# A change to a kernel

A Trainium2 kernel in raw Bass. Each change is traced through the code before it is run; then its result is given, and at the end why.

## The inputs

From the reference program:

~~~python
kernel_name = 'mk_perceiver_d1_seqx_r2_819b60'
~~~

The reference program's inputs, by name, type and shape:

~~~text
x: float32 [4, 128, 2048]
pos_BxS: int32 [4, 128]
ctx_1024: float32 [4, 2048, 512]
L0_xattn_attn_read_w: float32 [512, 3, 4]
L0_xattn_attn_read_g: float32 [1536]
L0_xattn_attn_read_b: float32 [1536]
L0_xattn_qkv_w: float32 [3, 512, 512]
L0_xattn_attn_wod_w: float32 [520, 512]
L0_xattn_attn_wab_w: float32 [112, 512]
L0_xattn_attn_wab_b: float32 [112]
L0_xattn_attn_du_w: float32 [512, 8]
L0_xattn_attn_du_b: float32 [512]
L0_xattn_mlp_read_w: float32 [512, 2, 4]
L0_xattn_mlp_read_g: float32 [1024]
L0_xattn_mlp_read_b: float32 [1024]
L0_xattn_mlp_wod_w: float32 [520, 2048]
L0_xattn_mlp_wab_w: float32 [112, 2048]
L0_xattn_mlp_wab_b: float32 [112]
L0_xattn_mlp_du_w: float32 [512, 8]
L0_xattn_mlp_du_b: float32 [512]
L0_attn_scales_q: float32 [16, 4096]
L0_attn_scales_k: float32 [16, 1024]
L0_attn_scales_v: float32 [16, 1024]
L0_attn_scales_o: float32 [32, 2048]
L0_attn_qw_q: int32 [2048, 4096]
L0_attn_qw_k: int32 [2048, 1024]
L0_attn_qw_v: int32 [2048, 1024]
L0_attn_qw_o: int32 [4096, 2048]
L0_ffn_base_w: float32 [2048, 2048]
L0_ffn_base_b: float32 [2048]
L0_ffn_A: float32 [64, 2048]
L0_ffn_B: float32 [16, 2048, 64]
L0_ffn_router_w: float32 [16, 2048]
~~~

## The kernel

This version passes the check below. Parts that the changes do not touch are left out, as marked.

~~~python
import numpy as np
import concourse.bass as bass
from concourse import mybir
from contextlib import ExitStack
F32 = mybir.dt.float32
F32R = mybir.dt.float32r
I32 = mybir.dt.int32
ALU = mybir.AluOpType
ACT = mybir.ActivationFunctionType
AXX = mybir.AxisListType.X
P = 128
B = 4
D = 2048
TOK = B * P
NT = 512
# ... lines 16 to 22 left out
    def __init__(self, eng, sem, base=0):
        self.eng, self.sem, self.base, self.n = eng, sem, base, 0
# ... lines 25 to 40 left out
    def sem(self, name):
        self.sems.append(self.nc.alloc_semaphore(name=self.prefix + name))
        return self.sems[-1]
# ... lines 44 to 52 left out
class Turned:
# ... lines 54 to 64 left out
    def turn(self, eng, banks, b):
        for g in range(4):
# ... lines 67 to 70 left out
            for c in range(4):
                last = eng.transpose(bank[:, c * P:(c + 1) * P],
                                     self.rows[b % len(self.rows)][:, (4 * g + c) * P:(4 * g + c + 1) * P], self.ident[:, :])
            last.then_inc(self.turned, 1)
# ... lines 75 to 101 left out
class Norm(Turned):
# ... lines 103 to 114 left out
    def pool(self, eng):
        eng.memset(self.nhalf[:, :], -0.5).then_inc(self.rstd_steps, 1)
        for b in range(B):
            one = slice(b, b + 1)
            eng.wait_ge(self.var_done, b + 1)
            eng.tensor_scalar(self.veps[:, one], self.mv[:, b, 1:2], EPS, None, ALU.add).then_inc(self.rstd_steps, 1)
            eng.wait_ge(self.rstd_steps, 2 * b + 2)
            eng.tensor_tensor(self.rstd[:, one], self.veps[:, one], self.nhalf[:, :], ALU.pow).then_inc(self.rstd_steps, 1)
    def moments(self, eng, b):
        for c in range(4):
            last = eng.bn_stats(self.stats[:, b, c, :], self.R[:, b, c * NT:(c + 1) * NT])
        last.then_inc(self.stats_done, 1)
# ... lines 127 to 176 left out
class Stream:
# ... lines 178 to 213 left out
    def dequantise(self, eng, r, t):
# ... lines 215 to 218 left out
        eng.scalar_tensor_tensor(out=self.w(t), in0=self.raw[g][:, t % GROUP, :], scalar=-ZERO,
                                 in1=self.scale[g % SCALE_SLOTS][:, t % GROUP * NT:(t % GROUP + 1) * NT],
                                 op0=ALU.add, op1=ALU.mult).then_inc(self.scaled, 1)
# ... lines 222 to 251 left out
    def product_features(self, eng, r, t, xh, xl, banks, first, last, free=None):
        eng.wait_ge(self.lo_done, r * ROUND + t + 1)
        wh, wl = self.WH[t % PART_SLOTS], self.WL[t % PART_SLOTS]
        for j, bank in enumerate(banks):
# ... lines 256 to 260 left out
            mm = eng.matmul(bank[:, :], wl[:, c], xh, start=False, stop=last)
        mm.then_inc(self.used, 1)
    def product_tokens(self, eng, r, t, xh, xl, banks, first, last, free=None):
        eng.wait_ge(self.lo_done, r * ROUND + t + 1)
        wh, wl = self.WH[t % PART_SLOTS], self.WL[t % PART_SLOTS]
        for b, bank in enumerate(banks):
# ... lines 267 to 271 left out
            mm = eng.matmul(bank[:, :], xl[:, c], wh[:, :], start=False, stop=last)
        mm.then_inc(self.used, 1)
def grouped_query_attention(nc, R, ident, wstream, scales, rope, causal):
# ... lines 275 to 283 left out
    with ExitStack() as ctx:
        s = Scope(nc, ctx, "g_")
        banks = s.banks()
# ... lines 287 to 296 left out
        S = s.sb("S", [P, B, P])
        E = s.sb("E", [P, B, P])
# ... lines 299 to 323 left out
        LAST = STEPS - 1
# ... lines 325 to 344 left out
        def _(pool):
            norm.pool(pool)
            def rope_add(h, dst):
                pool.wait_ge(rope_multiplied, h + 1)
                j = dst[1] % 2
                pool.tensor_tensor(dst[0], dst[0], turn[j][:, :], ALU.add).then_inc(rope_done, 1)
# ... lines 351 to 356 left out
        def _(dve):
# ... lines 358 to 369 left out
            def mask_max(i, j):
# ... lines 371 to 374 left out
                dve.scalar_tensor_tensor(out=S[:, :, :], in0=banks[4][:, :].rearrange("p (b k) -> p b k", b=B),
                                         scalar=SCALE, in1=bc(mask[:, :]), op0=ALU.mult, op1=ALU.add)\
# ... lines 377 to 390 left out
            def add_output(r, i, o, n, b):
                dve.wait_ge(st.used, tile_end(r, o + REP * n + REP - 1))
                out = R[:, b, n * NT:(n + 1) * NT]
                dve.tensor_tensor(out, output_banks(i, n)[b][:, :], out, ALU.add).then_inc(read_out, 1)
# ... lines 395 to 402 left out
            def outputs(r, i, o):
                last = isinstance(i, int) and i == LAST
                for t in range(O_TILES):
                    n = t // REP - 1
                    if last and n >= 0 and t % REP == 0:
# ... lines 408 to 412 left out
                    if not last and n >= 0 and t % REP < 2:
                        for b in (t % REP * 2, t % REP * 2 + 1):
                            add_output(r, i, o, n, b)
                    if last and t >= REP:
# ... lines 417 to 419 left out
                if last:
# ... lines 421 to 455 left out
        def _(act):
            def stage_values(i):
                act.activation(Vcur[:, :, :], V[:, :, bass.ds(i * P, P)], ACT.Copy).then_inc(v_staged, 1)
            def exponent(i, j):
# ... lines 460 to 463 left out
                for b in range(B):
                    last = act.activation(E[:, b, :], S[:, b, :], ACT.Exp, bias=nmax[j % 2][:, b:b + 1],
                                          accum_out=rsum[j % 2][:, b:b + 1])
                last.then_inc(exp_done, 1)
# ... lines 468 to 600 left out
XH_ = 512
C = 4
# ... lines 603 to 605 left out
PIECE = 4
# ... lines 607 to 609 left out
class Read:
# ... lines 611 to 631 left out
    def sums(self, eng, banks, b):
        x, tok = self.turned_x, slice(b * P, (b + 1) * P)
        eng.wait_ge(self.w_loaded, 16)
        eng.wait_ge(x.hi_done, 2 * (b + 1))
        eng.wait_ge(x.lo_done, 2 * (b + 1))
        for t in range(KD // PIECE):
            if b:
                eng.wait_ge(self.y_read, 4 * (b - 1) + t + 1)
            for j in range(PIECE):
                w = slice(j * P, j * P + 32 * self.outs)
                mm = eng.matmul(banks[t][:, w], x.XT[:, PIECE * t + j, tok], self.W[:, t, w], start=True, stop=True)
            mm.then_inc(self.summed, 1)
    def read_sums(self, eng, banks, b):
        for t in range(KD // PIECE):
            eng.wait_ge(self.summed, 4 * b + t + 1)
            src = banks[t][:, :].rearrange("p (j o h) -> p j o h", j=PIECE, h=32)
            for o in range(self.outs):
                last = eng.activation(self.Y[:, b, o, t * P:(t + 1) * P].rearrange("p (j h) -> p j h", j=PIECE),
                                      src[:, :, o, :], ACT.Copy)
            last.then_inc(self.y_read, 1)
    def norm(self, eng, b):
        eng.wait_ge(self.y_read, 4 * (b + 1))
        for o in range(self.outs):
            last = eng.bn_stats(self.stats[:, b, o, :], self.Y[:, b, o, :])
        last.then_inc(self.stats_done, 1)
        eng.wait_ge(self.stats_done, b + 1)
        for o in range(self.outs):
            last = eng.bn_aggr(self.mv[:, b, o, :], self.stats[:, b, o, :])
        last.then_inc(self.var_done, 1)
        eng.wait_ge(self.var_done, b + 1)
        eng.wait_ge(self.rstd_steps, 2 * b + 3)
        for o in range(self.outs):
            eng.tensor_scalar(self.Y[:, b, o, :], self.Y[:, b, o, :], self.mv[:, b, o, 0:1], self.rstd[:, b, o:o + 1],
                              ALU.subtract, ALU.mult).then_inc(self.scaled, 1)
    def pool(self, eng):
        eng.memset(self.nhalf[:, :], -0.5).then_inc(self.rstd_steps, 1)
        for b in range(B):
            eng.wait_ge(self.var_done, b + 1)
            eng.tensor_scalar(self.veps[:, b, :], self.mv[:, b, :, 1], EPS, None, ALU.add).then_inc(self.rstd_steps, 1)
            eng.wait_ge(self.rstd_steps, 2 * b + 2)
            eng.tensor_tensor(self.rstd[:, b, :], self.veps[:, b, :], self.nhalf[:, :].broadcast_to([P, self.outs]),
                              ALU.pow).then_inc(self.rstd_steps, 1)
    def turn(self, eng, banks, n):
        o, c = n // 4, n % 4
        eng.wait_ge(self.scaled, (B - 1) * self.outs + o + 1)
        if n >= len(banks):
            eng.wait_ge(self.affine_done, n + 1 - len(banks))
        for b in range(B):
            mm = eng.transpose(banks[n % len(banks)][:, b * P:(b + 1) * P], self.Y[:, b, o, c * P:(c + 1) * P],
                               self.ident[:, :])
        mm.then_inc(self.turned, 1)
    def affine(self, eng, banks, n, first=1):
        eng.wait_ge(self.turned, max(n + 1, first))
        if n >= 2:
            eng.wait_ge(self.lo_done, n - 1)
        eng.activation(self.F[n % 2][:, :], banks[n % len(banks)][:, :], ACT.Identity, bias=self.beta[:, n:n + 1],
                       scale=self.gamma[:, n:n + 1]).then_inc(self.affine_done, 1)
        eng.wait_ge(self.affine_done, n + 1)
        eng.activation(self.YH[:, n, :], self.F[n % 2][:, :], ACT.Copy).then_inc(self.hi_done, 1)
    def low_part(self, eng, n):
        eng.wait_ge(self.hi_done, n + 1)
        eng.tensor_tensor(self.YL[:, n, :], self.F[n % 2][:, :], f32(self.YH[:, n, :]), ALU.subtract)\
           .then_inc(self.lo_done, 1)
class Write:
    def __init__(self, s, H, R, G, side, sideT, ident, side_bias, DU):
        self.H, self.R, self.G = H, R, G
        self.log = [g[:, 0, :] for g in G]
        self.side, self.sideT = side, sideT
        self.ident, self.side_bias, self.DU = ident, side_bias, DU
        self.decay = s.sb("decay", [P, B, RH * AC])
        self.spl = s.sb("decay_log", [P, B, RH * AC])
        self.cn = s.sb("coef", [P, B, RH * AC])
        self.biased = s.sem("w_side_biased")
        self.side_turned = s.sem("w_side_turned")
        self.side_done = s.sem("w_side")
        self.pre_done = s.sem("w_pre")
        self.abs_done = s.sem("w_abs")
        self.exp_done = s.sem("w_exp")
        self.decay_log = s.sem("w_decay_log")
        self.delta_log = s.sem("w_delta_log")
        self.delta_done = s.sem("w_delta")
        self.coef_steps = s.sem("w_coef_steps")
        self.coef_done = s.sem("w_coef")
        self.arg_done = s.sem("w_arg")
        self.skip_done = s.sem("w_skip")
        self.a_done = s.sem("w_a")
        self.folded = s.sem("w_folded")
        self.factors_done = s.sem("w_factors")
        self.multiplied = s.sem("w_multiplied")
    def turn_side(self, eng, dst, b):
        eng.wait_ge(self.biased, b + 1)
        eng.transpose(dst, self.sideT[:, b * P:(b + 1) * P], self.ident[:, :]).then_inc(self.side_turned, 1)
    def expand_delta(self, eng, dst, b):
        eng.wait_ge(self.biased, b + 1)
        eng.matmul(dst[:, :], self.sideT[0:9, b * P:(b + 1) * P], self.DU[0:9, :], start=True, stop=True)\
           .then_inc(self.pre_done, 1)
    def add_bias(self, eng, src, b):
        eng.activation(self.sideT[:, b * P:(b + 1) * P], src, ACT.Identity, bias=self.side_bias[:, 0:1])\
           .then_inc(self.biased, 1)
    def exponents(self, eng, pre, b):
        eng.wait_ge(self.side_done, b + 1)
        eng.activation(self.spl[:, b, :], self.side[:, b, SIDE_A:SIDE_B], ACT.Abs).then_inc(self.abs_done, 1)
        eng.wait_ge(self.pre_done, b + 1)
        eng.activation(self.log[b], pre[:, :], ACT.Abs).then_inc(self.abs_done, 1)
        eng.wait_ge(self.abs_done, 2 * b + 1)
        eng.activation(self.spl[:, b, :], self.spl[:, b, :], ACT.Exp, scale=-1.0).then_inc(self.exp_done, 1)
        eng.wait_ge(self.abs_done, 2 * b + 2)
        eng.activation(self.log[b], self.log[b], ACT.Exp, scale=-1.0).then_inc(self.exp_done, 1)
    def logs(self, eng, b):
        eng.wait_ge(self.exp_done, 2 * b + 1)
        eng.activation(self.spl[:, b, :], self.spl[:, b, :], ACT.Ln, bias=1.0).then_inc(self.decay_log, 1)
        eng.wait_ge(self.exp_done, 2 * b + 2)
        eng.activation(self.log[b], self.log[b], ACT.Ln, bias=1.0).then_inc(self.delta_log, 1)
    def decays(self, eng, b):
        eng.wait_ge(self.arg_done, b + 1)
        eng.activation(self.G[b][:, 0:AC, :], self.G[b][:, 0:AC, :], ACT.Exp, scale=-1.0).then_inc(self.a_done, 1)
    def per_group(self, x):
        return x.unsqueeze(1).broadcast_to([P, HS, RH])
    def of_channel(self, x, b, c):
        return self.per_group(x[:, b, :].rearrange("p (r c) -> p r c", c=AC)[:, :, c])
    def grouped(self, x):
        return x.rearrange("p (s r) -> p s r", r=RH)
    def arguments(self, eng, b):
        d = self.grouped(self.G[b][:, AC, :])
        eng.wait_ge(self.coef_done, b + 1)
        eng.wait_ge(self.delta_done, b + 1)
        for c in range(AC):
            last = eng.tensor_tensor(self.grouped(self.G[b][:, c, :]), d, self.of_channel(self.decay, b, c), ALU.mult)
        last.then_inc(self.arg_done, 1)
        eng.wait_ge(self.arg_done, b + 1)
        eng.tensor_tensor(d, d, self.per_group(self.side[:, b, SIDE_SKIP:SIDE_SKIP + RH]), ALU.mult)\
           .then_inc(self.skip_done, 1)
    def copy_turned(self, eng, src, b, turned):
        eng.wait_ge(self.side_turned, turned)
        eng.tensor_copy(self.side[:, b, :], src).then_inc(self.side_done, 1)
    def softplus(self, eng, pre, b):
        eng.wait_ge(self.side_done, b + 1)
        eng.wait_ge(self.decay_log, b + 1)
        eng.scalar_tensor_tensor(out=self.decay[:, b, :], in0=self.side[:, b, SIDE_A:SIDE_B], scalar=0.0,
                                 in1=self.spl[:, b, :], op0=ALU.max, op1=ALU.add).then_inc(self.coef_steps, 1)
        eng.wait_ge(self.delta_log, b + 1)
        eng.scalar_tensor_tensor(out=self.G[b][:, AC, :], in0=pre[:, :], scalar=0.0, in1=self.log[b],
                                 op0=ALU.max, op1=ALU.add).then_inc(self.delta_done, 1)
        eng.wait_ge(self.coef_steps, 3 * b + 1)
        eng.tensor_scalar(self.spl[:, b, :], self.decay[:, b, :], SSM_EPS, None, ALU.add).then_inc(self.coef_steps, 1)
        eng.wait_ge(self.coef_steps, 3 * b + 2)
        eng.reciprocal(self.cn[:, b, :], self.spl[:, b, :]).then_inc(self.coef_steps, 1)
        eng.wait_ge(self.coef_steps, 3 * b + 3)
        eng.scalar_tensor_tensor(out=self.cn[:, b, :], in0=self.cn[:, b, :], scalar=-1.0, in1=self.side[:, b, SIDE_B:P],
                                 op0=ALU.mult, op1=ALU.mult).then_inc(self.coef_done, 1)
    def channels(self, x, b):
        return x[:, b, :].rearrange("p (n c) -> p c n", c=C)
    def fold(self, eng, b):
        G = self.G[b]
        eng.wait_ge(self.a_done, b + 1)
        h = self.channels(self.H, b)[:, 0:AC, :]
        eng.tensor_tensor(h, h, G[:, 0:AC, :], ALU.mult).then_inc(self.folded, 1)
        eng.wait_ge(self.folded, b + 1)
        eng.wait_ge(self.coef_done, b + 1)
        for c in range(AC):
            last = eng.scalar_tensor_tensor(out=self.grouped(G[:, c, :]), in0=self.grouped(G[:, c, :]), scalar=-1.0,
                                            in1=self.of_channel(self.cn, b, c), op0=ALU.add, op1=ALU.mult)
        if self.R is not None:
            last = eng.tensor_tensor(self.R[:, b, :], self.R[:, b, :], self.H[:, b, :], ALU.add)
        last.then_inc(self.factors_done, 1)
    def multiply(self, eng, out, b):
        G = self.G[b]
        eng.wait_ge(self.skip_done, b + 1)
        eng.wait_ge(self.factors_done, b + 1)
        eng.tensor_tensor(G[:, :, :], G[:, :, :], out.unsqueeze(1).broadcast_to([P, C, XH_]), ALU.mult)\
           .then_inc(self.multiplied, 1)
    def add(self, eng, b):
        x = self.channels(self.H if self.R is None else self.R, b)
        eng.wait_ge(self.multiplied, b + 1)
        eng.tensor_tensor(x, x, self.G[b][:, :, :], ALU.add)
def xattn_attention(nc, R, H, ident, x, read_w, wstream, gamma_d, beta_d, pos_d, inv_d, causal, side_w_d, side_bias_d, du_d):
    NH = 16
    HD = XH_ // NH
    HALF = HD // 2
    OUTS = 3
    TILES = OUTS * 4 + 4
    SCALE = 1.0 / float(np.sqrt(HD))
    PROJ = 0
    OUT = PROJ + OUTS * 4
    TWO_PI = 2.0 * np.pi
    C1 = 6.28125
    C2 = float(np.round((TWO_PI - C1) * 2.0 ** 17) / 2.0 ** 17)
    C3 = float(np.float32(TWO_PI - C1 - C2))
    MAGIC = 1.5 * 2.0 ** 23
    LIMIT = 3.1415925
    with ExitStack() as ctx:
        s = Scope(nc, ctx, "a_")
        banks = s.banks()
        norm = CopiedNorm(s, R, ident, [H[:, b, :] for b in range(B)])
        st = Stream(s, TILES, wstream)
        YH = norm.XH[:, 0:12, :]
        YL = norm.XL[:, 0:12, :]
        QT = s.over("XH", 12, "QT", [P, 4, TOK])
        KT = s.over("XL", 12, "KT", [P, 4, TOK])
        PT = s.over("XH", 0, "PT", [P, NH, P])
        OH = norm.XH[:, 4:8, :]
        OL = norm.XL[:, 4:8, :]
        Y = s.sb("Y", [P, B, OUTS, XH_])
        q_tok = Y[:, :, 0, :]
        k_tok = Y[:, :, 1, :]
        V = Y[:, :, 2, :]
        S = s.sb("S", [P, NH, P])
        F = [s.sb(f"F{n}", [P, TOK]) for n in range(2)]
        gamma = s.sb("gamma", [P, 4 * OUTS])
        beta = s.sb("beta", [P, 4 * OUTS])
        read = Read(s, OUTS, norm, s.over("XL", 12, "read_w", [P, KD // PIECE, NT]), Y, YH, YL, F, gamma, beta, ident)
        posi = s.sb("pos", [P, B], I32)
        posf = s.sb("posf", [P, B])
        inv = s.sb("inv", [P, HALF])
        ang = s.sb("ang", [P, B, HALF])
        kk = s.sb("kk", [P, B, HALF])
        sc = s.sb("sincos", [P, 3, B, HALF])
        mask = s.sb("mask", [P, P])
        nmax = s.sb("nmax", [P, NH])
        rsum = s.sb("rsum", [P, NH])
        rinv = s.sb("rinv", [P, NH])
        side_bias = s.sb("side_bias", [P, 1])
        DU = s.sb("DU", [9, XH_])
        side_w = s.sb("side_w", [P, NT])
        OT = F[0]
        side_product_done = s.sem("side_product_done")
        out_done = s.sem("out_done")
        out_copied = s.sem("out_copied")
        write = Write(s, H, None, [s.over(x, row, f"G{n}", [P, C, XH_]) for n, (x, row) in
                                   enumerate((("XH", 8), ("XL", 0), ("XL", 8), ("XH", 0)))],
                      q_tok[:, 1, :].rearrange("p (b n) -> p b n", b=B), k_tok[:, 1, :], ident, side_bias, DU)
        out_tok = [q_tok[:, 0, :], k_tok[:, 0, :]]
        x_loaded = [s.sem(f"x_loaded{b}") for b in range(B)]
        small_loaded = s.sem("small_loaded")
        table_steps = s.sem("table_steps")
        sin_done = s.sem("sin_done")
        rope_mult = s.sem("rope_mult")
        rope_done = s.sem("rope_done")
        v_read = s.sem("v_read")
        qk_turned = s.sem("qk_turned")
        qk_copied = s.sem("qk_copied")
        scores_done = s.sem("scores_done")
        masked = s.sem("masked")
        max_done = s.sem("max_done")
        exp_done = s.sem("exp_done")
        prob_turned = s.sem("prob_turned")
        prob_copied = s.sem("prob_copied")
        pv_done = s.sem("pv_done")
        rinv_done = s.sem("rinv_done")
        normalised = s.sem("normalised")
        o_copied = s.sem("o_copied")
        o_high = s.sem("o_high")
        o_low = s.sem("o_low")
        block = ctx.enter_context(nc.Block())
        pieces4 = lambda ap: ap.rearrange("p (c t) -> p c t", c=4)
        @block.sync
        def _(sp):
            for b in range(2):
                sp.dma_start(R[:, b, :], x[b, :, :]).then_inc(x_loaded[b], 16)
            for dst, src in ((gamma[:, :], gamma_d), (beta[:, :], beta_d), (posi[:, :], pos_d), (inv[:, :], inv_d),
                             (mask[:, :], causal), (side_w[:, :], side_w_d), (side_bias[:, :], side_bias_d), (DU[:, :], du_d)):
                sp.dma_start(dst, src).then_inc(small_loaded, 16)
            read.load(sp, read_w)
            st.loads(sp)
        SMALL = 8 * 16
        @block.gpsimd
        def _(pool):
            norm.pool(pool)
            read.pool(pool)
            for n in range(2 * B):
# ... lines 902 to 911 stand in the diff
                dve.wait_ge(x_loaded[b], 16)
                norm.moments(dve, b)
            moments(0)
            moments(1)
            norm.scale(dve, 0)
            norm.copy(dve, banks[0:4], 0, 1)
            moments(2)
            norm.scale(dve, 1)
            norm.copy(dve, banks[0:4], 1, 1)
            moments(3)
            norm.scale(dve, 2)
            norm.scale(dve, 3)
            norm.copy(dve, banks[0:4], 2, 1)
            read.norm(dve, 0)
            norm.copy(dve, banks[0:4], 3, 1)
            for b in range(1, B):
                read.norm(dve, b)
            st.begin_vector(dve)
            for n in range(4 * OUTS):
                read.low_part(dve, n)
                if n == 3 or n == 7:
                    st.at_vector(dve, 0, PROJ + n // 4 * 2)
                    st.at_vector(dve, 0, PROJ + n // 4 * 2 + 1)
            link = Chain(dve, table_steps)
            dve.wait_ge(small_loaded, SMALL)
            link(dve.tensor_copy(posf[:, :], posi[:, :]))
            link(dve.tensor_tensor(ang[:, :, :], posf[:, :].unsqueeze(2).broadcast_to([P, B, HALF]),
                                   inv[:, :].unsqueeze(1).broadcast_to([P, B, HALF]), ALU.mult))
            link(dve.tensor_scalar(kk[:, :, :], ang[:, :, :], 1.0 / TWO_PI, MAGIC, ALU.mult, ALU.add))
            link(dve.tensor_scalar(kk[:, :, :], kk[:, :, :], MAGIC, None, ALU.subtract))
            for part in (C1, C2, C3):
                link(dve.scalar_tensor_tensor(out=ang[:, :, :], in0=kk[:, :, :], scalar=-part, in1=ang[:, :, :],
                                              op0=ALU.mult, op1=ALU.add))
            link(dve.tensor_scalar(sc[:, 1, :, :], ang[:, :, :], np.pi / 2, None, ALU.add))
            link(dve.tensor_scalar(kk[:, :, :], sc[:, 1, :, :], LIMIT, -TWO_PI, ALU.is_gt, ALU.mult))
            link(dve.tensor_tensor(sc[:, 1, :, :], sc[:, 1, :, :], kk[:, :, :], ALU.add))
            link(dve.tensor_copy(sc[:, 0, :, :], ang[:, :, :]))
            link(dve.tensor_scalar(sc[:, 0:2, :, :], sc[:, 0:2, :, :], LIMIT, -LIMIT, ALU.min, ALU.max))
            dve.wait_ge(sin_done, 1)
            link(dve.tensor_scalar(sc[:, 2, :, :], sc[:, 0, :, :], -1.0, None, ALU.mult))
            heads = lambda ap: ap.rearrange("p (h d) -> p h d", d=HALF)
            halves = lambda ap: ap.rearrange("p (h two d) -> p h two d", two=2, d=HALF)
            def rope(n):
                which, b = n // B, n % B
                bank, dst, turn = banks[4 * which + b], (q_tok, k_tok)[which][:, b, :], F[n % 2][:, :]
                dve.wait_ge(st.used, PROJ + 4 * (which + 1))
                if n < 2:
                    dve.wait_ge(read.lo_done, 11 + n)
                if n >= 2:
                    dve.wait_ge(rope_done, n - 1)
                dve.tensor_tensor(heads(dst), heads(bank[:, :]),
                                  sc[:, 1, b, :].unsqueeze(1).broadcast_to([P, 2 * NH, HALF]), ALU.mult)
                dve.tensor_tensor(halves(turn)[:, :, 0, :], halves(bank[:, :])[:, :, 1, :],
                                  sc[:, 2, b, :].unsqueeze(1).broadcast_to([P, NH, HALF]), ALU.mult)
                dve.tensor_tensor(halves(turn)[:, :, 1, :], halves(bank[:, :])[:, :, 0, :],
                                  sc[:, 0, b, :].unsqueeze(1).broadcast_to([P, NH, HALF]), ALU.mult)\
                   .then_inc(rope_mult, 1)
            for n in range(2 * B):
                st.at_vector(dve, 0, PROJ + 4 + n)
                rope(n)
            for t in range(PROJ + 12, OUT + 2):
                st.at_vector(dve, 0, t)
            def masked_scores(b, r):
                n = 4 * b + r + 1
                dve.wait_ge(scores_done, n)
                if b:
                    dve.wait_ge(prob_turned, n - 4)
                dve.scalar_tensor_tensor(
                    out=S[:, 4 * r:4 * r + 4, :], in0=banks[r][:, :].rearrange("p (c k) -> p c k", c=4),
                    scalar=SCALE, in1=mask[:, :].unsqueeze(1).broadcast_to([P, 4, P]), op0=ALU.mult, op1=ALU.add)\
                   .then_inc(masked, 1)
                dve.wait_ge(masked, n)
                dve.tensor_reduce(nmax[:, 4 * r:4 * r + 4], S[:, 4 * r:4 * r + 4, :], AXX, ALU.max, negate=True)\
                   .then_inc(max_done, 1)
            def normalise(b, r):
                n = 4 * b + r + 1
                heads = slice(4 * r, 4 * r + 4)
                dve.wait_ge(exp_done, n)
                dve.reciprocal(rinv[:, heads], rsum[:, heads]).then_inc(rinv_done, 1)
                dve.wait_ge(rinv_done, n)
                dve.tensor_tensor(S[:, heads, :], S[:, heads, :], rinv[:, heads].unsqueeze(2).broadcast_to([P, 4, P]),
                                  ALU.mult).then_inc(normalised, 1)
            for r in range(4):
                masked_scores(0, r)
            for r in range(4):
                normalise(0, r)
            for b in range(B):
                more = b + 1 < B
                if more:
                    for r in range(4):
                        masked_scores(b + 1, r)
                    normalise(b + 1, 0)
                    normalise(b + 1, 1)
                dve.wait_ge(o_high, b + 1)
                tok = slice(b * P, (b + 1) * P)
                dve.tensor_tensor(OL[:, :, tok], pieces4(banks[4][:, :]), f32(OH[:, :, tok]), ALU.subtract).then_inc(o_low, 1)
                if more:
                    normalise(b + 1, 2)
# ... lines 1010 to 1018 stand in the diff
            dve.wait_ge(out_copied, B)
            write.multiply(dve, out_tok[(B - 1) % 2], B - 1)
            write.add(dve, B - 1)
        @block.scalar
        def _(act):
            act.wait_ge(x_loaded[0], 16)
            for b in range(2, B):
                act.dma_start(R[:, b, :], x[b, :, :]).then_inc(x_loaded[b], 16)
            norm.copy(act, banks[0:4], 0, 0)
            norm.copy(act, banks[0:4], 1, 0)
            for b in range(B):
                read.read_sums(act, banks[4:8], b)
                if b + 2 < B:
                    norm.copy(act, banks[0:4], b + 2, 0)
            st.begin_scalar(act)
            act.wait_ge(small_loaded, SMALL)
            for n in range(4 * OUTS):
                read.affine(act, banks[4:8], n)
                if n == 3 or n == 7:
                    st.at_scalar(act, 0, PROJ + n // 4 * 2)
                    st.at_scalar(act, 0, PROJ + n // 4 * 2 + 1)
            act.wait_ge(table_steps, 12)
            act.activation(sc[:, 0:2, :, :], sc[:, 0:2, :, :], ACT.Sin).then_inc(sin_done, 1)
            for t in range(PROJ + 4, OUT + 2):
                st.at_scalar(act, 0, t)
            for b in range(B):
                act.activation(V[:, b, :], banks[b][:, :], ACT.Copy).then_inc(v_read, 1)
            for n in range(2 * B):
                act.wait_ge(qk_turned, n + 1)
                act.activation((QT, KT)[n % 2][:, :, n // 2 * P:(n // 2 + 1) * P], pieces4(banks[4 + n % 4][:, :]), ACT.Copy)\
                   .then_inc(qk_copied, 1)
            def exponents(b, r):
                n = 4 * b + r + 1
                act.wait_ge(max_done, n)
                if b and r == 0:
                    act.wait_ge(rinv_done, 4 * b)
                for h in range(4 * r, 4 * r + 4):
                    last = act.activation(S[:, h, :], S[:, h, :], ACT.Exp, bias=nmax[:, h:h + 1],
                                          accum_out=rsum[:, h:h + 1])
                last.then_inc(exp_done, 1)
            for r in range(4):
                exponents(0, r)
            for b in range(B):
                for r in range(4):
                    act.wait_ge(prob_turned, 4 * b + r + 1)
                    if b:
                        act.wait_ge(pv_done, b)
                    act.activation(PT[:, 4 * r:4 * r + 4, :], banks[4 + r][:, :].rearrange("p (c q) -> p c q", c=4),
                                   ACT.Copy).then_inc(prob_copied, 1)
                if b + 1 < B:
                    exponents(b + 1, 0)
                    exponents(b + 1, 1)
                act.wait_ge(pv_done, b + 1)
                act.activation(OT[:, :], banks[4][:, :], ACT.Copy).then_inc(o_copied, 1)
                act.activation(OH[:, :, b * P:(b + 1) * P], pieces4(banks[4][:, :]), ACT.Copy).then_inc(o_high, 1)
                if b + 1 < B:
                    exponents(b + 1, 2)
                act.wait_ge(side_product_done, b + 1)
# ... lines 1077 to 1085 stand in the diff
                    act.wait_ge(write.multiplied, b - 1)
                act.activation(out_tok[b % 2], banks[5][:, :], ACT.Copy).then_inc(out_copied, 1)
            write.decays(act, B - 1)
        @block.tensor
        def _(pe):
            def turn(b):
                pe.wait_ge(norm.scaled, b + 1)
                norm.turn(pe, banks[0:4], b)
            turn(0)
            turn(1)
            for b in range(B):
                read.sums(pe, banks[4:8], b)
                if b + 2 < B:
                    turn(b + 2)
            def project(o, use, free):
                for k in range(4):
                    pe.wait_ge(read.lo_done, 4 * o + k + 1)
                    st.product_tokens(pe, 0, PROJ + 4 * o + k, YH[:, 4 * o + k, :], YL[:, 4 * o + k, :], use, k == 0, k == 3,
                                      free if k == 0 else None)
            for n in range(8):
                read.turn(pe, banks[4:8], n)
            project(0, banks[0:4], None)
            for n in range(8, 12):
                read.turn(pe, banks[4:8], n)
            project(1, banks[4:8], lambda b: pe.wait_ge(read.affine_done, 9 + b))
            project(2, banks[0:4], lambda b: pe.wait_ge(rope_mult, b + 1))
            for n in range(2 * B):
                which, b = n % 2, n // 2
                pe.wait_ge(rope_done, which * B + b + 1)
                if n < 4:
                    pe.wait_ge(rope_mult, B + n + 1)
                else:
                    pe.wait_ge(qk_copied, n - 3)
                for c in range(4):
                    mm = pe.transpose(banks[4 + n % 4][:, c * P:(c + 1) * P], (q_tok, k_tok)[which][:, b, c * P:(c + 1) * P],
                                      ident[:, :])
                mm.then_inc(qk_turned, 1)
            def scores(b):
                pe.wait_ge(qk_copied, 2 * b + 2)
                t = slice(b * P, (b + 1) * P)
                for r in range(4):
                    if b:
                        pe.wait_ge(masked, 4 * (b - 1) + r + 1)
                    f = slice(HD * r, HD * (r + 1))
                    for c in range(4):
                        mm = pe.matmul(banks[r][:, c * P:(c + 1) * P], QT[f, c, t], KT[f, c, t], start=True, stop=True)
                    mm.then_inc(scores_done, 1)
            pe.wait_ge(v_read, B)
            scores(0)
            pe.wait_ge(qk_copied, 2 * B)
            for b in range(B):
                for r in range(4):
                    pe.wait_ge(normalised, 4 * b + r + 1)
                    if b:
                        pe.wait_ge((o_low, out_copied, write.side_done, write.delta_done)[r], b)
                    for c in range(4):
                        mm = pe.transpose(banks[4 + r][:, c * P:(c + 1) * P], S[:, 4 * r + c, :], ident[:, :])
                    mm.then_inc(prob_turned, 1)
                if b + 1 < B:
                    scores(b + 1)
                pe.wait_ge(prob_copied, 4 * (b + 1))
                for c in range(4):
                    for r in range(4):
                        f = slice(HD * (4 * c + r), HD * (4 * c + r + 1))
                        mm = pe.matmul(banks[4][HD * r:HD * (r + 1), c * P:(c + 1) * P], V[:, b, f], PT[:, 4 * r + c, :],
                                       start=True, stop=True)
                mm.then_inc(pv_done, 1)
                pe.wait_ge(o_copied, b + 1)
                for k in range(4):
                    w = slice(k * P, (k + 1) * P)
                    mm = pe.matmul(banks[6][:, 0:P], side_w[:, w], OT[:, w], start=k == 0, stop=k == 3)
                mm.then_inc(side_product_done, 1)
                pe.wait_ge(o_low, b + 1)
                tok = slice(b * P, (b + 1) * P)
                def project_out(k):
                    pe.wait_ge(st.lo_done, OUT + k + 1)
                    wh, wl = st.WH[(OUT + k) % PART_SLOTS][:, :], st.WL[(OUT + k) % PART_SLOTS][:, :]
                    pe.matmul(banks[5][:, :], OH[:, k, tok], wh, start=k == 0, stop=False)
                    pe.matmul(banks[5][:, :], OH[:, k, tok], wl, start=False, stop=False)
                    return pe.matmul(banks[5][:, :], OL[:, k, tok], wh, start=False, stop=k == 3)
                project_out(0)
                project_out(1)
                write.turn_side(pe, banks[6][:, P:2 * P], b)
                write.expand_delta(pe, banks[7], b)
                project_out(2)
                project_out(3).then_inc(out_done, 1)
def xattn_mlp(nc, R, H, ident, read_w, wstream, gamma_d, beta_d, side_bias_d, du_d):
# ... lines 1173 to 1178 left out
    with ExitStack() as ctx:
        s = Scope(nc, ctx, "m_")
        banks = s.banks()
# ... lines 1182 to 1187 left out
        Y = s.over("YH", 0, "Y", [P, B, OUTS, XH_])
# ... lines 1189 to 1194 left out
        write = Write(s, H, R, [s.over(x, row, f"G{n}", [P, C, XH_]) for n, (x, row) in
# ... lines 1196 to 1214 left out
        def _(pool):
            read.pool(pool)
            for b in range(B):
                write.arguments(pool, b)
            for b in range(POOL_ADDS):
                write.add(pool, b)
# ... lines 1221 to 1223 left out
        def _(dve):
# ... lines 1225 to 1260 left out
            for n, t in enumerate(range(OUT + 1, TILES)):
                st.at_vector(dve, 0, t)
                if n == 0:
                    for b in range(B):
                        write.copy_turned(dve, banks[1][:, b * P:(b + 1) * P], b, B)
                if n in (4, 5):
                    for b in (2 * n - 8, 2 * n - 7):
                        write.softplus(dve, PRE[b], b)
                if n in (7, 9, 11, 13):
                    write.fold(dve, (n - 7) // 2)
            dve.wait_ge(st.used, TILES)
            for b in range(B):
                write.multiply(dve, banks[4 + b][:, :], b)
                if b >= POOL_ADDS:
                    write.add(dve, b)
        @block.scalar
        def _(act):
# ... lines 1278 to 1307 left out
            for n, t in enumerate(range(OUT, TILES)):
                st.at_scalar(act, 0, t)
                if n == 0:
                    act.wait_ge(st.used, OUT)
                    for b in range(B):
                        write.add_bias(act, banks[0][:, b * P:(b + 1) * P], b)
                if n in (2, 3):
                    for b in (2 * n - 4, 2 * n - 3):
                        write.exponents(act, PRE[b], b)
                if n == 4:
                    for b in range(B):
                        write.logs(act, b)
                if 8 <= n < 8 + B:
                    write.decays(act, n - 8)
        @block.tensor
        def _(pe):
# ... lines 1324 to 1359 left out
            for k in range(M // P):
                st.product_tokens(pe, 0, OUT + k, XH[:, k, :], XL[:, k, :], banks[4:8], k == 0, k == M // P - 1)
                if k == 0:
                    for b in range(B):
                        write.turn_side(pe, banks[1][:, b * P:(b + 1) * P], b)
                        if b < 2:
                            write.expand_delta(pe, PRE[b], b)
                if k == 1:
                    pe.wait_ge(write.side_done, B)
                    for b in (2, 3):
                        write.expand_delta(pe, PRE[b], b)
def routed_ffn(nc, R, ident, wstream, router, iota, bias, out):
# ... lines 1372 to 1380 left out
    with ExitStack() as ctx:
        s = Scope(nc, ctx, "f_")
        banks = s.banks()
# ... lines 1384 to 1429 left out
        def _(pool):
            norm.pool(pool)
            pool.wait_ge(small_loaded, 48)
            for b in range(B):
                pool.wait_ge(norm.scaled, b + 1)
                pool.tensor_tensor(R[:, b, :], R[:, b, :], bias_all[:, :], ALU.add).then_inc(bias_added, 1)
        @block.vector
        def _(dve):
# ... lines 1438 to 1449 left out
            link(dve.tensor_reduce(small[:, 1, :], pr[:, :, :], AXX, ALU.add))
            link(dve.reciprocal(small[:, 2, :], small[:, 1, :]))
            link(dve.tensor_tensor(pr[:, :, :], pr[:, :, :], bce(small[:, 2, :]), ALU.mult))
            for n in range(2):
# ... lines 1454 to 1456 left out
                link(dve.scalar_tensor_tensor(out=key[:, :, :], in0=key[:, :, :], scalar=BIG,
                                              in1=io[:, :].unsqueeze(1).broadcast_to([P, B, EXPERTS]),
                                              op0=ALU.mult, op1=ALU.add))
                link(dve.tensor_reduce(small[:, 5, :], key[:, :, :], AXX, ALU.min))
                link(dve.tensor_tensor(one[n][:, :, :], key[:, :, :], bce(small[:, 5, :]), ALU.is_equal))
                if n == 0:
                    link(dve.scalar_tensor_tensor(out=pr[:, :, :], in0=one[0][:, :, :], scalar=-2.0,
                                                  in1=pr[:, :, :], op0=ALU.mult, op1=ALU.add))
            link(dve.tensor_tensor(small[:, 6, :], small[:, 3, :], small[:, 4, :], ALU.add))
            link(dve.tensor_scalar(small[:, 6, :], small[:, 6, :], 1e-6, None, ALU.add))
# ... lines 1467 to 1471 left out
            link(dve.tensor_tensor(wt[:, :, :], one[0][:, :, :], one[1][:, :, :], ALU.add))
# ... lines 1473 to 1485 left out
            def add_output(r, t, n, b):
                dve.wait_ge(st.used, r * ROUND + t + 1)
                o = R[:, b, bass.ds(n * NT, NT)]
                dve.tensor_tensor(o, banks[b][:, :], o, ALU.add).then_inc(out_added, 1)
# ... lines 1490 to 1653 left out
def perceiver_layer(nc, t, out):
    with ExitStack() as ctx:
        R = ctx.enter_context(nc.sbuf_tensor("residual", [P, B, D], F32))
# ... lines 1657 to 1663 left out
        with nc.sbuf_tensor("hidden", [P, B, D], F32) as H:
# ... lines 1665 to 1679 left out
~~~

## The check

Each version is built for the chip and then run in the instruction-level simulator with its race detector on. The run must end, and the outputs must be finite and agree with the reference within bounds. A version can fail by a data race, a semaphore race, a deadlock, NaN or inf, wrong values, a read of memory that it has not written, or a refusal by the build. The simulator fills memory that was never written with NaN and refuses most reads of bytes that still belong to an earlier tile.

## Change 1, to the kernel above

~~~diff
--- before.py
+++ after.py
@@ -902,10 +902,11 @@
                 dst = (q_tok, k_tok)[n // B][:, n % B, :]
                 pool.wait_ge(rope_mult, n + 1)
                 pool.tensor_tensor(dst, dst, F[n % 2][:, :], ALU.add).then_inc(rope_done, 1)
-            for b in range(B):
+            for b in range(B - 1):
                 write.arguments(pool, b)
                 if b:
                     write.add(pool, b - 1)
+            write.add(pool, B - 2)
         @block.vector
         def _(dve):
             def moments(b):
@@ -1010,9 +1011,12 @@
                 write.copy_turned(dve, banks[6][:, P:2 * P], b, b + 1)
                 if more:
                     normalise(b + 1, 3)
-                write.softplus(dve, banks[7], b)
                 if b:
                     write.fold(dve, b - 1)
+                write.softplus(dve, banks[7], b)
+                if not more:
+                    write.arguments(dve, b)
+                if b:
                     dve.wait_ge(out_copied, b)
                     write.multiply(dve, out_tok[(b - 1) % 2], b - 1)
             write.fold(dve, B - 1)
@@ -1077,9 +1081,9 @@
                 write.add_bias(act, banks[6][:, 0:P], b)
                 if b + 1 < B:
                     exponents(b + 1, 3)
-                write.exponents(act, banks[7], b)
                 if b:
                     write.decays(act, b - 1)
+                write.exponents(act, banks[7], b)
                 write.logs(act, b)
                 act.wait_ge(out_done, b + 1)
                 if b >= 2:
~~~

### Trace

1. The hunks, in order.
   - Pool: `write.arguments` now runs for b = 0..2 (was 0..3), then `write.add(pool, B - 2)`. Touches `G[b]`, `H`, `arg_done`, `skip_done`, `multiplied`.
   - DVE: `write.fold(dve, b - 1)` moves ahead of `write.softplus(dve, banks[7], b)`. At b = 3 `write.arguments(dve, 3)` is added between softplus and `multiply(2)`. Touches `G[3]`, `decay`, `side`, `arg_done`, `skip_done`.
   - Act: `write.decays(act, b - 1)` moves ahead of `write.exponents(act, banks[7], b)`.

2. Pool by hand: args(0); args(1), add(0); args(2), add(1); add(2). The add order is 0, 1, 2 and DVE still does add(3). `add(2)` waits `multiplied >= 3`, reached by DVE's `multiply(2)` at b = 3. Each batch row is added once, on its own columns of `H`.

3. Could the moved folds and decays deadlock? At b = 1 DVE's `fold(0)` waits `a_done >= 1`, from Act's `decays(0)`, which waits `arg_done >= 1`, from Pool's args(0), which needs `coef_done` and `delta_done` 1 from softplus(0) one trip earlier. At b = 3, `fold(2)` needs args(2); Pool reaches it after add(0), which needs `multiplied >= 1` from trip b = 1. Act's `decays(2)` needs the same args(2). At the end DVE's `fold(3)` waits `a_done >= 4`; Act's `decays(3)` waits `arg_done >= 4`, supplied by DVE before that. No cycle.

4. Do the moved operations touch each other's data? `fold(b-1)` uses `cn[b-1]`, `G[b-1]`, `H` row b-1; `softplus(b)` writes `decay[b]`, `spl[b]`, `cn[b]` and `G[b][:, AC]`. These are separate. `decays(b-1)` and `exponents(b)` likewise use separate G tiles. Bank 7 stays guarded by `pre_done` and, for the next use, `delta_done`.

5. Are the DVE operands of args(3) ready and legal? They are SBUF tensor_tensor multiplies, and `G[3]` lies on `XH` rows 0 to 3, where `PT` was (16*128 = 2048 elements, four 512 rows). Act's `exponents(3)` follows its own `pv_done >= 4`, and softplus(3) waits `delta_log >= 4` before writing `G[3][:, AC]`. args(3) waits `coef_done >= 4` and `delta_done >= 4`, then `arg_done >= 4` before overwriting `d`. That access is ordered.

6. Two engines now increment `arg_done`: Pool three times, DVE once. Can DVE's increment stand in for Pool's third? Before args(3), DVE passed `fold(2)`, that is `a_done >= 3`, which Act's `decays(2)` raised after `arg_done >= 3`. At that point only Pool had incremented, so DVE's is always the fourth. The count closes through the moved fold.

7. `skip_done` is shared the same way. Pool's args(2) increments `arg_done` to 3, then waits `arg_done >= 3`, then issues `eng.tensor_tensor(d, d, self.per_group(...), ALU.mult)` with `.then_inc(self.skip_done, 1)`. The chain of step 6 starts at the `arg_done` increment, before this skip product. Does anything else order Pool's skip(2) ahead of DVE's skip(3)?
   - softplus(3) waits `side_done`, `decay_log`, `delta_log`: none comes from Pool's skip.
   - Act at b = 3 waits `write.multiplied` 2, which rests on skip(1) only.
   - Pool's `add` has no increment.
   The only wait on `skip_done` is in `multiply`. Nothing orders the two.

8. Now the wait. At b = 3 DVE runs fold(2), softplus(3), args(3), then `multiply(2)` with `eng.wait_ge(self.skip_done, b + 1)`, that is 3. In the old code only Pool incremented, so 3 meant skip(0), skip(1), skip(2). Now it can be skip(0), skip(1) from Pool plus skip(3) from DVE. The wait can pass while Pool still writes `G[2][:, AC, :]`, which `multiply(2)` reads and overwrites through `G[:, :, :]`.

9. Does the other wait of `multiply(2)` cover it? `factors_done >= 3` comes from DVE's own `fold(2)`, which touches `G[2][:, 0:AC, :]` and not row AC. No cover. The Trainium skill's architecture page says engines run in parallel and are ordered only through semaphores, so Pool's usual head start over Act's exponentials is timing, not order. The last one, `multiply(3)`, waits 4 and needs all four increments, so it is sound.

10. Weighing: the moves are free of deadlock and `arg_done` holds. The fault is `skip_done >= 3` in `multiply(2)`, which two different sets of increments can meet. An unordered access to `G[2]` row AC is its consequence, and wrong values would need an unlucky schedule. The ambiguous wait comes first, so a semaphore race is the forecast.

Verdict before the run: it fails with a semaphore race (chance of passing: 7 in 100).

### Result

The version failed with a semaphore race.

~~~text
SemaphoreRace: DVE (I-663) waits for semaphore $141 a_w_skip >= 3, which can be met by Pool (I-186) (incremented it to 3) and also by DVE (I-660) (incremented it to 4): on hardware the wait may pass after either.
~~~

## Trying a fix

Steps 7 and 8 found it: DVE's I-663 is the `skip_done >= 3` wait of `multiply(2)`, Pool's I-186 is skip(2), DVE's I-660 is skip(3). A repair can order skip(3) after skip(2); a wait before the new `arguments` call touches no other caller.

~~~diff
--- before.py
+++ after.py
@@ -1016,4 +1016,5 @@
                 write.softplus(dve, banks[7], b)
                 if not more:
+                    dve.wait_ge(write.skip_done, b)
                     write.arguments(dve, b)
                 if b:
~~~

At b = 3 the new wait asks for 3 while only Pool can have incremented, so DVE's increment is ordered after Pool's three and the later wait in `multiply(2)` is safe. Pool's skip(2) needs `multiplied >= 2`, raised in trip b = 2, and `arg_done >= 3`, already passed through fold(2), so no cycle appears. A hidden second fault, on the shared `arg_done` or on `G[3]`, is the remaining risk; steps 5 and 6 make it small. Chance of passing: 92 in 100.

The patched version passed the check.

The run confirms that the added wait cures the race; the patched version was not run on a chip. Batch 3's argument products on DVE can no longer overlap Pool's skip product for batch 2, but the rest of the change stays. The forecast's "needs `multiplied >= 2`" is false: Pool runs `write.arguments(pool, 2)` before `add(1)`, so skip(2) needs only `multiplied >= 1`, raised in trip b = 1.

## Why change 1 failed

The rule that decides the case: an increment that a wait for at least a count did not count, and that can stand in for one that it counted, must be ordered after the wait or after the increments that the wait counted. The message shows that the check enforces it. On a chip the wait could pass early and give wrong values (not run). In the original kernel Pool alone incremented `skip_done`, in order.

The trace in hindsight. The cause was reached. Steps 7 and 8 decided it, and step 9 rightly found no cover in `factors_done`. Step 6 holds by its chain through `fold(2)`; the patched version still shares `arg_done` between the two engines and passes. It also keeps the moved folds and decays, so its run agrees with step 3 on deadlock and with step 4 on shared data.

To carry over. When one call in a series moves to another engine, check each shared counter that the series increments: a wait for an earlier count is sound if the moved increment is ordered after that wait, or after the increments of that same counter that the wait counts, not merely after those of a neighbouring counter.
